# A change to a kernel

A Trainium2 kernel in raw Bass. Each change is traced through the code before it is run; then its result is given, and at the end why.

## The inputs

From the reference program:

~~~python
kernel_name = 'mk_decoder_postln_d4_seqx_r4_2deed3'
~~~

The reference program's inputs, by name, type and shape:

~~~text
x: float32 [4, 1024, 256]
ctx_1024: float32 [4, 77, 256]
fside_BxS2_0: float32 [4, 77]
L0_attn_W_qkv: float32 [768, 256]
L0_attn_b_qkv: float32 [768]
L0_attn_W_proj: float32 [256, 256]
L0_attn_b_proj: float32 [256]
L0_attn_s_act_qkv: float32 []
L0_attn_zp_act_qkv: float32 []
L0_attn_s_w_qkv: float32 [768]
L0_attn_zp_w_qkv: float32 [768]
L0_attn_s_attn: float32 []
L0_attn_zp_attn: float32 []
L0_attn_s_act_proj: float32 []
L0_attn_zp_act_proj: float32 []
L0_attn_s_w_proj: float32 [256]
L0_attn_zp_w_proj: float32 [256]
L0_xattn_Wq: float32 [256, 256]
L0_xattn_Wk: float32 [256, 256]
L0_xattn_Wv: float32 [256, 256]
L0_xattn_Wo: float32 [256, 256]
L0_ffn_wg: float32 [256, 8]
L0_ffn_w_gate: float32 [8, 256, 1024]
L0_ffn_w_down: float32 [8, 1024, 256]
L1_attn_Wq: float32 [256, 256]
L1_attn_bq: float32 [256]
L1_attn_Wk: float32 [256, 256]
L1_attn_bk: float32 [256]
L1_attn_Wv: float32 [256, 256]
L1_attn_bv: float32 [256]
L1_attn_q_scale: float32 [16]
L1_attn_q_bias: float32 [16]
L1_attn_k_scale: float32 [16]
L1_attn_k_bias: float32 [16]
L1_attn_v_scale: float32 [16]
L1_attn_v_bias: float32 [16]
L1_attn_Wo: float32 [256, 256]
L1_attn_bo: float32 [256]
L1_ffn_wqkv: float32 [2, 256, 1536]
L1_ffn_q_scale: float32 [2, 64]
L1_ffn_k_scale: float32 [2, 64]
L1_ffn_wo: float32 [2, 512, 256]
L1_ffn_ln_g: float32 [2, 256]
L1_ffn_ln_b: float32 [2, 256]
L1_ffn_w1: float32 [2, 256, 1364]
L1_ffn_b1: float32 [2, 1364]
L1_ffn_w2: float32 [2, 682, 256]
L1_ffn_b2: float32 [2, 256]
L2_attn_norm_w: float32 [256]
L2_attn_in_proj_w: float32 [1024, 256]
L2_attn_conv_w: float32 [512, 1, 4]
L2_attn_conv_b: float32 [512]
L2_attn_x_proj_w: float32 [96, 512]
L2_attn_dt_proj_w: float32 [512, 64]
L2_attn_dt_proj_b: float32 [512]
L2_attn_A_log: float32 [512, 16]
L2_attn_D: float32 [512]
L2_attn_out_proj_w: float32 [256, 512]
L2_xattn_W: float32 [256, 512]
L2_xattn_b: float32 [256]
L2_ffn_W_fc: float32 [1024, 256]
L2_ffn_W_proj: float32 [256, 1024]
L3_attn_Wq: float32 [256, 256]
L3_attn_bq: float32 [256]
L3_attn_Wk: float32 [256, 64]
L3_attn_bk: float32 [64]
L3_attn_Wv: float32 [256, 64]
L3_attn_bv: float32 [64]
L3_attn_Wc: float32 [64, 64]
L3_attn_We: float32 [64, 64]
L3_attn_Wo: float32 [256, 256]
L3_attn_bo: float32 [256]
L3_attn_gamma: float32 [256]
L3_attn_beta: float32 [256]
L3_xattn_Wq: float32 [256, 256]
L3_xattn_Wkv: float32 [256, 512]
L3_xattn_Wout: float32 [256, 256]
L3_xattn_bout: float32 [256]
L3_ffn_w_queries: float32 [256, 256]
L3_ffn_keys: float32 [4, 128, 2, 32]
L3_ffn_down_embed: float32 [4096, 256]
L3_ffn_up_embed: float32 [4096, 256]
L3_ffn_w_gate: float32 [512, 256]
L3_ffn_w_up: float32 [512, 256]
L3_ffn_w_down: float32 [256, 512]
~~~

## The kernel

This version passes the check below. Parts that the changes do not touch are left out, as marked.

~~~python
from contextlib import ExitStack, contextmanager
import concourse.bass as bass
from concourse import mybir
F32 = mybir.dt.float32
BF16 = mybir.dt.bfloat16
U32 = mybir.dt.uint32
U8 = mybir.dt.uint8
ALU = mybir.AluOpType
ACT = mybir.ActivationFunctionType
AX = mybir.AxisListType
P = 128
BATCH, SEQ, DIM = 4, 1024, 256
TOKENS = BATCH * SEQ
CTX = 77
FC = DIM // P
GROUP = 512
GROUPS = TOKENS // GROUP
HEADS, HEAD = 16, 16
SLOT = 32
PACK = P // SLOT
HGS = HEADS // PACK
PADDED = HEADS * SLOT
TILES = SEQ // P
# ... lines 24 to 167 left out
def centre_products(chip, weights, biases=()):
# ... lines 169 to 171 left out
    with ExitStack() as ctx:
        means = ctx.enter_context(sbuf(nc, "weight_means", [chunks[0].shape[0], len(chunks)], F32))
        bias_ps = ctx.enter_context(banks(nc, "bias_mean", [P, GROUP], F32))
        with step(nc, "bias_means dve_step") as (block, bias_means, dve_step):
# ... lines 176 to 183 left out
            def _(dve):
# ... lines 185 to 188 left out
                for n, chunk in enumerate(chunks):
                    then(nc.vector.tensor_scalar(chunk, chunk, means[:, n:n + 1], None, ALU.subtract))
                for n, bias in enumerate(biases):
# ... lines 192 to 203 left out
HALF_HEADS = P // HEAD
HALVES = SEQ // GROUP
PER_HALF = GROUP // P
def stack_parts(nc, sp, scratch, parts, stack, tokens, which, m, written, stacked, at):
# ... lines 208 to 210 left out
    for n, pair in enumerate(PAIRS):
        sp.dma_start(stack[n * HEAD:(n + 1) * HEAD, m * HALF_HEADS:(m + 1) * HALF_HEADS, 0:tokens],
                     scratch[pair[which], m * P:(m + 1) * P, 0:tokens].rearrange("(h r) t -> r h t", r=HEAD)).then_inc(stacked, 16)
def split_attention(chip, mode, params, key_bias=None, norm=None, quant=None):
    nc, io = chip.nc, chip.io
    w, wo, b_qk, v_bias, bo = params
    quantised, normed, causal, cross = (mode == m for m in ("quant", "normed", "causal", "cross"))
    own, context, maxed = not cross, cross or causal, not quantised
    extra = PARTS if cross or quantised else 0
    max_row = STACK + extra
    rows = max_row + (PARTS if maxed else 0)
    scale = quant[:, 3:4] if quantised else HEAD ** -0.5
# ... lines 223 to 231 left out
    slots = [(g, half, kt, off) for g in range(HGS) for half in range(HALVES) for kt, off in items(half)]
    last_slot = {(g, half): n for n, (g, half, _, _) in enumerate(slots)}
    diagonal = lambda half, kt: causal and kt is not None and kt >= PER_HALF * half
    def first_pass(g):
        out = []
        for qt in range(TILES):
            if context:
                out.append((qt, None, None))
            if own:
                out += [(qt, i, j) for i in range(PACK) for j in range(1 + qt // PER_HALF if causal else HALVES)]
        return out
    ring_kinds = ("project", "vproj", "vars", "spread", "max", "turn", "sums", "normal", "out", "out_mean", "out_var", "out_spread")
    stage_pieces = 1 if cross else HALVES * FC
    ring_banks, out_banks = (3, 1) if maxed and own else (2, HALVES)
    per_group = len(slots) // HGS
    def prepare(m, nx):
        out = [("stage", m, nx, piece) for piece in range(stage_pieces)] + ([("contexts", m, nx)] if context else [])
        for t in range(sides):
            out += [("project", m, nx, t, j) for j in range(HALVES)]
            out += [("squares", m, nx, t)] if normed else [("split", m, nx, t)]
        out += [("vproj", m, nx, j) for j in range(HALVES)] if own else []
        if normed:
            out += [("vars", m, nx, t) for t in range(sides)]
            out += [(kind, m, nx) for kind in ("vsquares", "vsum", "roots", "inverse", "wide")]
            for t in range(sides):
                out += [("spread", m, nx, t, j) for j in range(HALVES)] + [("split", m, nx, t)]
            out.append(("vaffine", m, nx))
        return out
# ... lines 260 to 266 stand in the diff
            steps = [("project", m, nx, 0, 0), ("project", m, nx, 0, 1), ("split", m, nx, 0), ("project", m, nx, 1, 0), ("project", m, nx, 1, 1),
                     ("split", m, nx, 1), ("vproj", m, nx, 0), ("vproj", m, nx, 1)]
            return where + list(zip((at + k for k in (2, 4, 5, 6, 8, 9, 11, 13)), steps))
        steps = [("project", m, nx, 0, 0), ("project", m, nx, 0, 1), ("project", m, nx, 1, 0), ("squares", m, nx, 0), ("project", m, nx, 1, 1),
# ... lines 271 to 285 stand in the diff
        places = 3 * per_group
        plan = {}
        def put(n, place, step_):
            plan.setdefault(3 * n + place, []).append(step_)
# ... lines 290 to 299 stand in the diff
            put(n + 4, 0 if quantised else 1, ("scaled", g, half))
        for g in range(HGS):
            target, nx = (g + 1) % HGS, (g + 1) // HGS
            jobs = first_pass(target) if maxed and (not nx or has_next) else []
            if not jobs:
                continue
            cost = lambda job: 0.2 + (PACK * CTX if job[1] is None else min(GROUP, (job[0] + 1) * P - job[2] * GROUP) if causal else GROUP) / 960
            last = places - 9
            base = places * g
# ... lines 309 to 316 left out
        if quantised:
            for steps in plan.values():
                steps.sort(key=lambda step_: {"scaled": 0, "normal": 2}.get(step_[0], 1))
        order = []
        for n in range(len(slots) + 5):
            live = n < len(slots)
# ... lines 323 to 326 left out
            order += [("values", n - 1)] if 0 < n <= len(slots) else []
            order += plan.get(3 * n + 2, [])
        return order
    def main_order(has_next):
        order, due, turned = [], {}, []
        sums_after, normal_after, at_once = (2, 4, 2 if maxed else 1) if own else (1, 2, len(prepare(0, 0)))
        for n, (g, half, kt, off) in enumerate(slots):
            s = n % per_group
            if s == 0:
                ahead = prepare(1, 0) if g == 0 else prepare(0, 1) if has_next and g == HGS // 2 else []
            target, nx = ((g + 1) % HGS, (g + 1) // HGS)
            jobs = first_pass(target) if maxed and (not nx or has_next) else []
            spread = max(1, per_group - 3)
# ... lines 340 to 343 left out
            while turned:
                order.append(("scaled",) + turned.pop(0))
# ... lines 346 to 349 left out
            if n:
                order.append(("values", n - 1))
                if last_slot[slots[n - 1][:2]] == n - 1:
                    order.append(("raw",) + slots[n - 1][:2])
                    due.setdefault(n + sums_after, []).append(("sums",) + slots[n - 1][:2])
                    done = slots[n - 1][:2]
                    due.setdefault(n + normal_after - (1 if own else 0), []).append(("den_wide",) + done)
                    due.setdefault(n + normal_after, []).append(("normal",) + done)
                    if not quantised:
                        due[n + normal_after].append(("scaled",) + done)
            order += take() + maxima(target, nx, share[cuts[1]:])
            late = [s_ for s_ in due.get(n + 1, []) if s_[0] == "normal"] if quantised else []
# ... lines 362 to 365 left out
            if jobs and s == min(spread, per_group - 1):
                order.append(("turn", target, nx))
        for n in sorted(due):
            order += due[n]
            if quantised:
                order += [("scaled",) + s_[1:] for s_ in due[n] if s_[0] == "normal"]
# ... lines 372 to 374 left out
    with ExitStack() as ctx:
# ... lines 376 to 378 left out
        joined = sb("joined_heads", [P, FC, SEQ])
        out_sq = sb("out_squares", [P, HALVES, FC, GROUP]) if own else None
# ... lines 381 to 389 left out
        stage = chip.z
# ... lines 391 to 444 left out
        def attend(order, b, b_next, b_before, s_ps, r_ps, o_ps):
            place = {}
            for step_ in order:
                place[step_] = sum(1 for other in place if other[0] == step_[0])
            ring = {step_: r for r, step_ in enumerate(s for s in order if s[0] in ring_kinds)}
# ... lines 450 to 456 left out
            with step(nc, "staged now_ready keys_loaded squares_ready v_squares v_summed roots_ready inverse_ready root_wide affine_ready v_scaled v_done "
# ... lines 458 to 464 left out
                stacked, heads_joined = (stacked_0, stacked_1), (joined_0, joined_1)
# ... lines 466 to 469 left out
                def split(eng, ops, then, step_):
# ... lines 471 to 474 left out
                    else:
                        eng.wait_ge(ring_read, ring[("project", m, nx, t, HALVES - 1)] + 1)
# ... lines 477 to 487 left out
                def _(pe):
# ... lines 489 to 502 left out
                    for step_ in order:
                        kind = step_[0]
                        if kind == "project":
                            _, m, nx, t, j = step_
                            out = ring_bank(step_)
                            pe.wait_ge(staged, stage_pieces * k_of(step_) + (1 if cross else FC * (j + 1)))
# ... lines 509 to 519 left out
                        elif kind == "vars":
                            _, m, nx, t = step_
                            out = ring_bank(step_)
                            pe.wait_ge(squares_ready, place[("squares", m, nx, t)] + 1)
# ... lines 524 to 534 left out
                        elif kind == "max":
# ... lines 536 to 539 left out
                            heads = range(PACK) if i is None else [i]
                            for i_ in heads:
                                h = PACK * g + i_
                                lhs = q_stack[0:max_row, h, qt * P:(qt + 1) * P]
                                if i is None:
# ... lines 545 to 553 left out
                        elif kind == "turn":
                            out = ring_bank(step_)
                            pe.wait_ge(top_ready, turns[step_] + 1)
                            nc.tensor.matmul(out[0:PARTS * PACK * TILES, 0:P], top_parts[:, :, :, :].rearrange("p a i q -> p (a i q)"),
                                             chip.id_bf[:, :], start=True, stop=True).then_inc(ring_ready, 1)
                        elif kind == "scores":
                            _, n, pair = step_
                            g, half, kt, off = slots[n]
                            e = 2 * n + pair
                            if n % per_group == 0 and pair == 0:
# ... lines 564 to 566 left out
                            if e >= 2:
                                pe.wait_ge(scores_read if quantised else probs_ready, e - 1)
                            for i in range(2):
                                h = PACK * g + 2 * pair + i
                                k_rows = CTX if kt is None else P
                                keys = keys_now[0:rows, h, :] if kt is None else k_stack[0:rows, h, kt * P:(kt + 1) * P]
# ... lines 573 to 579 left out
                        elif kind == "values":
                            n = step_[1]
                            g, half, kt, off = slots[n]
                            k_rows = CTX if kt is None else P
                            first, final = (kt, off) == items(half)[0], (kt, off) == items(half)[-1]
                            pe.wait_ge(probs_ready, 2 * n + 2)
                            if own and n == old_slots:
                                pe.wait_ge(ring_read, ring[("vproj", 1, 0, HALVES - 1)] + 1)
                                if normed:
                                    pe.wait_ge(v_done, place[("vaffine", 1, 0)] + 1)
                            if first and HALVES * g + half >= out_banks:
                                pe.wait_ge(raw_ready, HALVES * g + half - out_banks + 1)
                            for i in range(PACK):
                                h = PACK * g + i
                                vals = values_now[:, h, :] if kt is None else v[:, kt, h, :]
                                last = nc.tensor.matmul(o_ps[SLOT * i:SLOT * (i + 1), half % out_banks, off:GROUP], vals,
                                                        probs[0:k_rows, n % 2, i // 2, i % 2, off:GROUP], start=first, stop=final)
                            last.then_inc(outputs_added, 1)
# ... lines 598 to 604 stand in the diff
                            last.then_inc(ring_ready, 1)
# ... lines 606 to 611 stand in the diff
                        elif kind == "out_mean":
                            j = step_[1]
                            out = ring_bank(step_)
                            pe.wait_ge(ring_read, ring[("out", j, FC - 1)] + 1)
                            for c in range(FC):
                                last = nc.tensor.matmul(out, chip.c(C_MEAN), x_of(b_before, j, c), start=(c == 0), stop=(c == FC - 1))
                            last.then_inc(ring_ready, 1)
                        elif kind == "out_var":
                            j = step_[1]
# ... lines 621 to 624 left out
                                    last = nc.tensor.matmul(out[:, t:t + 1], out_sq[:, j, c, t * P:(t + 1) * P], chip.c(C_MEAN, 1), start=(c == 0), stop=(c == FC - 1))
                            last.then_inc(ring_ready, 1)
                        elif kind == "out_spread":
                            j = step_[1]
                            out = ring_bank(step_)
                            pe.wait_ge(out_inverse_ready, 1)
                            for t in range(PER_HALF):
                                last = nc.tensor.matmul(out[:, t * P:(t + 1) * P], chip.root[:, j, t:t + 1].to_broadcast((P, P)), chip.c(C_ID), start=True, stop=True)
                            last.then_inc(ring_ready, 1)
# ... lines 634 to 640 stand in the diff
                            last.then_inc(ring_ready, 1)
                @block.scalar
                def _(act):
                    for step_ in order:
                        kind = step_[0]
                        if kind == "stage" and not quantised:
                            _, m, nx, piece = step_
                            stage_free(act, step_)
                            if cross:
                                now = chip.xt[:, :, bass.ds(batch_of(nx) * SEQ, SEQ)].rearrange("p c (j t) -> p j c t", j=HALVES)
                                nc.scalar.activation(stage[:, :, :, :], now, ACT.Copy).then_inc(staged, 1)
                            else:
                                nc.scalar.activation(x(piece % FC, piece // FC), x_of(batch_of(nx), piece // FC, piece % FC), ACT.Copy).then_inc(staged, 1)
                        elif kind == "squares":
                            _, m, nx, t = step_
                            act.wait_ge(ring_read, ring[("project", m, nx, t, HALVES - 1)] + 1)
                            if k_of(step_):
                                before = prepared[k_of(step_) - 1]
                                act.wait_ge(ring_ready, ring[("spread",) + before + (sides - 1, HALVES - 1)] + 1)
                            nc.scalar.activation(squares[:, t, :], features[:, t, :], ACT.Square).then_inc(squares_ready, 1)
                        elif kind == "vsquares":
                            _, m, nx = step_
                            act.wait_ge(ring_read, ring[("vproj", m, nx, HALVES - 1)] + 1)
                            act.wait_ge(ring_ready, ring[("vars", m, nx, 0)] + 1)
                            nc.scalar.activation(squares[:, 0, :].rearrange("p (t h d) -> p t h d", t=TILES, d=HEAD), v[:, :, heads_of(m), 0:HEAD],
                                                 ACT.Square).then_inc(v_squares, 1)
                        elif kind == "roots":
                            _, m, nx = step_
                            act.wait_ge(ring_read, ring[("vars", m, nx, sides - 1)] + 1)
# ... lines 670 to 672 left out
                        elif kind == "wide":
                            _, m, nx = step_
                            act.wait_ge(inverse_ready, 2 * k_of(step_) + 2)
                            act.wait_ge(ring_ready, ring[("vars", m, nx, sides - 1)] + 1)
                            for t in range(sides):
                                nc.scalar.activation(wide_root[:, t, :].rearrange("p (n d) -> p n d", d=HEAD),
                                                     head_root[:, t, :, :].rearrange("p t (h o) -> p (t h) o", o=1).to_broadcast((P, TILES * HALF_HEADS, HEAD)),
                                                     ACT.Copy).then_inc(root_wide, 1)
                        elif kind == "scores":
                            _, n, pair = step_
                            g, half, kt, off = slots[n]
                            e = 2 * n + pair
                            k_rows = CTX if kt is None else P
                            if n >= 2:
                                act.wait_ge(outputs_added, n - 1)
                            dst = probs[0:k_rows, n % 2, pair, :, off:GROUP]
                            if quantised:
                                act.wait_ge(scores_read, e + 1)
                                nc.scalar.activation(dst, levels[:, e % 2, :, :], ACT.Exp, bias=quant[:, 4:5], scale=scale).then_inc(probs_ready, 1)
                            else:
                                act.wait_ge(scores_ready, e + 1)
                                nc.scalar.activation(dst, s_ps[0:k_rows, 2 * (e % 2):2 * (e % 2) + 2, off:GROUP], ACT.Exp,
                                                     scale=scale).then_inc(probs_ready, 1)
                        elif kind == "raw":
# ... lines 697 to 703 stand in the diff
                            j = step_[1]
                            act.wait_ge(ring_read, ring[("out_mean", j) if quantised else ("out", j, FC - 1)] + 1)
                            for c in range(FC):
                                nc.scalar.activation(out_sq[:, j, c, :], x_of(b_before, j, c), ACT.Square).then_inc(out_squared, 1)
                        elif kind == "out_root":
                            act.wait_ge(ring_read, ring[("out_var", HALVES - 1)] + 1)
                            nc.scalar.activation(chip.root[:, :, :], chip.root[:, :, :], ACT.Sqrt, bias=chip.eps[:, 0:1]).then_inc(out_root_ready, 1)
                        elif kind == "den_wide":
                            _, g, half = step_
                            act.wait_ge(ring_read, ring[("sums", g, half)] + 1)
                            nc.scalar.activation(wide_inverse[:, half % raws, :, :], inverse[:, half % raws, :].rearrange("p (n o) -> p n o", o=1)
                                                 .to_broadcast((P, PER_HALF * PACK, SLOT)), ACT.Copy).then_inc(wide_ready, 1)
                @block.vector
                def _(dve):
                    then = in_order(dve, dve_step)
                    tt, ts, copy = nc.vector.tensor_tensor, nc.vector.tensor_scalar, nc.vector.tensor_copy
                    for step_ in order:
                        kind = step_[0]
                        held = ("normal",) + step_[1:] if kind == "scaled" else step_
                        if held in ring and kind != "normal":
                            r = ring[held]
# ... lines 725 to 727 left out
                        if kind == "stage" and quantised:
                            _, m, nx, piece = step_
                            stage_free(dve, step_)
                            part = x(piece % FC, piece // FC)
                            fake_quant(nc, then, part, byte_room[:, 0:GROUP], x_of(batch_of(nx), piece // FC, piece % FC), quant[:, 8:11], part).then_inc(staged, 1)
                        elif kind == "project":
# ... lines 734 to 736 left out
                            factor = quant[:, 1:2] if quantised and t == 0 else 1.0
# ... lines 738 to 740 left out
                        elif kind == "vproj":
                            _, m, nx, j = step_
                            if nx and b is not None:
# ... lines 744 to 746 left out
                            if v_bias is None:
                                copy(out, rows_).then_inc(ring_read, 1)
                            else:
                                bias = v_bias[:, m * P:(m + 1) * P].rearrange("p (o h d) -> p o h d", o=1, d=HEAD).to_broadcast((P, PER_HALF, HALF_HEADS, HEAD))
                                tt(out, rows_, bias, ALU.add).then_inc(ring_read, 1)
                        elif kind == "vars":
                            t = step_[3]
                            copy(head_root[:, t, :, :], src[:, 0:TILES * HALF_HEADS].rearrange("p (t h) -> p t h", t=TILES)).then_inc(ring_read, 1)
# ... lines 755 to 757 left out
                        elif kind == "inverse":
# ... lines 759 to 764 left out
                            tt(every, every, value_root[:, :, :].rearrange("p t (h o) -> p t h o", o=1).to_broadcast((P, TILES, HALF_HEADS, HEAD)),
# ... lines 766 to 772 left out
                        elif kind == "max":
                            _, g, nx, qt, i, j = step_
                            if i is None:
# ... lines 776 to 781 left out
                        elif kind == "turn":
# ... lines 783 to 795 left out
                            copy(top_rows[:, :], src[0:PARTS * PACK * TILES, 0:P]).then_inc(ring_read, 1)
# ... lines 797 to 820 left out
                        elif kind == "out_spread":
                            j = step_[1]
                            for c in range(FC):
                                part = x_of(b_before, j, c)
# ... lines 825 to 828 left out
                        elif kind == "sums":
                            _, g, half = step_
                            nc.vector.reciprocal(inverse[:, half % raws, :], src[:, 0:PER_HALF * PACK]).then_inc(ring_read, 1)
                        elif kind == "scaled":
                            _, g, half = step_
                            out = ot[:, place[step_] % 2, :]
                            if place[step_] >= 2:
                                dve.wait_ge(heads_joined[place[step_] % 2], 16 * PACK * (place[step_] // 2))
                            tt(out, raw_out[:, half % raws, :], src, ALU.mult).then_inc(ring_read, 1)
                            if quantised:
# ... lines 839 to 841 left out
                def _(pool):
                    then = in_order(pool, pool_step)
                    tt, copy = nc.gpsimd.tensor_tensor, nc.gpsimd.tensor_copy
                    for step_ in order:
                        kind = step_[0]
                        if kind == "contexts":
                            _, m, nx = step_
                            if nx and b is not None:
# ... lines 850 to 857 left out
                        elif kind == "vaffine":
# ... lines 859 to 861 left out
                            wide = lambda n: norm[1][:, n, :].rearrange("p (o u d) -> p o u d", o=1, u=1).to_broadcast((P, TILES, HALF_HEADS, HEAD))
# ... lines 863 to 865 left out
                def _(sp):
                    for step_ in order:
                        kind = step_[0]
                        if kind == "contexts" and not cross:
                            _, m, nx = step_
                            if nx and b is not None:
                                sp.wait_ge(scores_ready, 2 * old_slots)
                            for n, pair in enumerate(PAIRS):
                                source = context_parts[pair[1], m * P:(m + 1) * P, bass.ds(batch_of(nx) * CTX, CTX)]
                                sp.dma_start(keys_now[n * HEAD:(n + 1) * HEAD, heads_of(m), :], source.rearrange("(h r) t -> r h t", r=HEAD)).then_inc(keys_loaded, 16)
                        elif kind == "split":
                            _, m, nx, t = step_
                            count = sides * k_of(step_) + t
                            if nx and b is not None:
# ... lines 880 to 882 left out
                        elif kind == "turn":
                            g = step_[1]
                            sp.wait_ge(ring_read, ring[step_] + 1)
                            sp.dma_start(top_dram.rearrange("p i (q n) -> (p i q) n", n=P), top_rows[:, :]).then_inc(top_written, 16)
                            sp.wait_ge(top_written, 16 * (turns[step_] + 1))
                            sp.dma_start(q_stack[max_row:rows, PACK * g:PACK * (g + 1), :], top_dram).then_inc(top_loaded, 16)
                        elif kind == "scaled":
                            _, g, half = step_
                            if quantised:
# ... lines 892 to 910 stand in the diff
        def batch(order, b, b_next, b_before=None, closes=True):
            with banks(nc, "scores", [P, 4, GROUP], F32) as s_ps, banks(nc, "ring", [P, ring_banks, GROUP], F32) as r_ps, \
                    banks(nc, "outputs", [P, out_banks, GROUP], F32) as o_ps:
                attend(order, b, b_next, b_before, s_ps, r_ps, o_ps)
            if b is not None and closes:
                with banks(nc, "norm_psum", [P, 8, GROUP], F32) as norm_ps:
                    add_norm(chip, [bass.ds(b * SEQ + j * GROUP, GROUP) for j in range(HALVES)], norm_ps,
                             product=(wo, lambda j, k: joined[:, k, j * GROUP:(j + 1) * GROUP]), bias=bo, zero_mean=not quantised)
        batch(first_order, None, 0)
# ... lines 920 to 928 left out
def context_stacks(chip, mode, params, key_bias, f, parts, scratch, keys_c, values_c):
# ... lines 930 to 932 left out
    with banks(nc, "context_psum", [P, 2 + BATCH, GROUP], F32) as ps, step(
# ... lines 934 to 956 left out
        def _(dve):
            then = in_order(dve, dve_step)
            jobs = []
            if key_bias is not None:
# ... lines 961 to 963 left out
            for n, (src, dst, ready) in enumerate(jobs):
# ... lines 965 to 974 left out
        def _(sp):
            if key_bias is not None:
# ... lines 977 to 991 left out
            if keys_c is not None:
                sp.wait_ge(stacked, 16 * (len(PAIRS) * FC + (HEADS if key_bias is not None else 0)))
# ... lines 994 to 1213 left out
def linear_chunks(chip, q_f, k_f, k_rows, v_rows, ot):
    nc = chip.nc
    with ExitStack() as ctx:
# ... lines 1217 to 1227 left out
        with step(nc, "products_ready masked_ready state_summed state_ready out_ready raw_ready sums_ready inverse_ready wide_ready spread_ready out_done dve_step") as (
# ... lines 1229 to 1231 left out
            def _(pe):
# ... lines 1233 to 1239 left out
                def outputs(c):
                    if c >= 2:
                        pe.wait_ge(raw_ready, c - 1)
# ... lines 1243 to 1255 left out
                def sums(c):
                    pe.wait_ge(raw_ready, c + 1)
# ... lines 1258 to 1263 left out
                def spread(c):
                    pe.wait_ge(wide_ready, c + 1)
# ... lines 1266 to 1281 left out
            def _(dve):
                then = in_order(dve, dve_step)
                keep = chip.c(C_KEEPT).rearrange("p (o n) -> p o n", o=1).to_broadcast((P, REPEAT, P))
                for c in range(TILES + 3):
# ... lines 1286 to 1303 left out
                    if 2 <= c <= TILES + 1:
                        i = c - 2
                        dve.wait_ge(sums_ready, i + 1)
                        if i >= 2:
                            dve.wait_ge(wide_ready, i - 1)
# ... lines 1309 to 1316 left out
            def _(act):
                for c in range(TILES + 2):
                    if c < TILES:
# ... lines 1320 to 1322 left out
                        nc.scalar.activation(raw[:, c % 2, :], out_ps[:, c % 2, :], ACT.Copy).then_inc(raw_ready, 1)
                    if 1 <= c <= TILES:
                        i = c - 1
                        act.wait_ge(inverse_ready, i + 1)
                        nc.scalar.activation(wide[:, i % 2, :, :], inverse[:, i % 2, :].rearrange("p (n o) -> p n o", o=1)
                                             .to_broadcast((P, KV_HEADS * REPEAT, SLOT)), ACT.Copy).then_inc(wide_ready, 1)
def context_mlp(chip):
    nc, io = chip.nc, chip.io
    with ExitStack() as ctx:
        rows = ctx.enter_context(sbuf(nc, "context_rows", [CTX, BATCH, DIM], F32))
        stage = ctx.enter_context(sbuf(nc, "context_stage", [P, FC, CTX], F32))
# ... lines 1334 to 1338 left out
        with nc.Fori(0, BATCH) as b:
            tok = lambda j: bass.ds(b * SEQ + j * GROUP, GROUP)
            with banks(nc, "hidden_psum", [P, 2, GROUP], F32) as ps, step(nc, "staged products_ready hidden_ready") as (
                    block, staged, products_ready, hidden_ready):
                @block.vector
                def _(dve):
                    nc.vector.tensor_copy(stage[:, :, :], chip.ctx_t[:, :, bass.ds(b * CTX, CTX)]).then_inc(staged, 1)
# ... lines 1346 to 1361 left out
def concat_context(chip):
    nc, io = chip.nc, chip.io
    with ExitStack() as ctx:
# ... lines 1365 to 1367 left out
        sums = sb("context_sums", [P, FC, BATCH])
# ... lines 1369 to 1372 left out
        with banks(nc, "shift_psum", [P, FC, BATCH], F32) as ps, step(nc, "sums_ready shift_ready dve_step") as (block, sums_ready, shift_ready, dve_step):
            @block.vector
            def _(dve):
                nc.vector.reduce_sum(sums[:, :, :], chip.ctx_t[:, :, :].rearrange("p c (b s) -> p c b s", b=BATCH), AX.X).then_inc(sums_ready, 1)
# ... lines 1377 to 1396 left out
def spiking_ffn(chip):
# ... lines 1398 to 1400 left out
    steps, beta, threshold = 5, 0.9, 1.0
    with ExitStack() as ctx:
# ... lines 1403 to 1410 left out
        def group(now, following):
            with step(nc, "h_ready relu_ready squared y_ready y_taken dve_step") as (block, h_ready, relu_ready, squared, y_ready, y_taken, dve_step):
# ... lines 1413 to 1436 left out
                if now is not None:
                    @block.vector
                    def _(dve):
# ... lines 1440 to 1444 left out
                        for s in range(1, steps):
                            before = y if s == 1 else mem
# ... lines 1447 to 1457 left out
EXPERTS, EXPERT_INNER = 8, 1024
CAPACITY = 2 * TOKENS // EXPERTS
TOKEN_TILES = TOKENS // P
ROUND_EXPERTS = 4
def token_rows(chip, rows, logits=None, gate_w=None):
    nc = chip.nc
    per = GROUP // P
    with ExitStack() as ctx:
        stage = ctx.enter_context(sbuf(nc, "token_stage", [P, FC, GROUP], F32))
        turn_ps = ctx.enter_context(banks(nc, "rows_psum", [P, per, DIM], F32))
        logit_ps = ctx.enter_context(banks(nc, "logits_psum", [P, per, EXPERTS], F32))
        with nc.Fori(0, GROUPS) as g, step(nc, "staged turned logits_ready copied") as (block, staged, turned, logits_ready, copied):
            @block.vector
            def _(dve):
                nc.vector.tensor_copy(stage[:, :, :], chip.xt[:, :, group_slice(g)]).then_inc(staged, 1)
# ... lines 1473 to 1503 left out
        slot = sb("slots", [P, 2, N])
# ... lines 1505 to 1576 left out
def expert_ffn(chip):
    nc, io = chip.nc, chip.io
    slots = EXPERTS * CAPACITY
# ... lines 1580 to 1582 left out
    with ExitStack() as ctx:
        sb = lambda name, shape, dt=F32: ctx.enter_context(sbuf(nc, name, shape, dt))
        place, scatter_to = sb("place", [P, 2, TOKEN_TILES], U32), sb("scatter_to", [P, 2, TOKEN_TILES], U32)
        gates = sb("gates", [P, 2, TOKEN_TILES])
        with ExitStack() as early:
# ... lines 1588 to 1606 left out
            with nc.Block() as block:
                @block.gpsimd
                def _(pool):
                    pool.wait_ge(zeroed, 16 * whole.shape[0])
                    for t in range(TOKEN_TILES):
                        for k in range(2):
                            nc.gpsimd.indirect_dma_start(
                                out=dispatched, out_offset=bass.IndirectOffsetOnAxis(ap=scatter_to[:, k, t:t + 1], axis=0),
                                in_=rows[:, t, :], in_offset=None, bounds_check=slots - 1, oob_is_err=False).then_inc(scattered, 16)
                    pool.wait_ge(scattered, 16 * 2 * TOKEN_TILES)
        with ExitStack() as mid:
# ... lines 1618 to 1627 left out
            with nc.Fori(0, EXPERTS // ROUND_EXPERTS) as round_, step(
# ... lines 1629 to 1632 left out
                every, first = range(ROUND_EXPERTS), round_ * ROUND_EXPERTS
                @block.sync
                def _(sp):
                    def fetch(e):
# ... lines 1637 to 1640 left out
                        sp.dma_start(taken[:, i, :, :], dispatched[bass.ds((first + e) * CAPACITY, CAPACITY), :].rearrange("(t p) d -> p t d", p=P)).then_inc(taken_loaded[i], 16)
                        sp.dma_start(w1[:, i, :, :], io["L0_ffn_w1"][bass.ds((first + e) * DIM, DIM), :].rearrange("(c p) f -> p c f", p=P)).then_inc(weights_loaded[i], 16)
                        sp.dma_start(w2[:, i, :, :], io["L0_ffn_w2"][bass.ds((first + e) * EXPERT_INNER, EXPERT_INNER), :].rearrange("(c p) d -> p c d", p=P)).then_inc(weights_loaded[i], 16)
                    fetch(0)
                    fetch(1)
                    for e in every:
                        sp.wait_ge(made_ready, tiles * (e + 1))
                        sp.dma_start(produced[bass.ds((first + e) * CAPACITY, CAPACITY), :].rearrange("(t p) d -> p t d", p=P), made[:, e % 2, :, :]).then_inc(stored[e % 2], 16)
# ... lines 1649 to 1707 left out
def combine(chip, ctx, produced, place, gates):
# ... lines 1709 to 1713 left out
    at = sb("place_now", [P, tiles, 2], U32)
# ... lines 1715 to 1717 left out
    def gather(g):
        def program(block, staged):
            @block.gpsimd
            def _(pool):
                nc.gpsimd.tensor_copy(at[:, :, :].rearrange("p t k -> p k t"), place[:, :, bass.ds(g * tiles, tiles)]).then_inc(staged, 1)
# ... lines 1723 to 1777 left out
        self.first = c % TILES == 0
# ... lines 1779 to 1799 left out
def window_attention(chip, layer, inner):
    nc, io = chip.nc, chip.io
    H2, HP, half, late = 2 * WIDE_HEADS, WIDE_HEADS // 2, WIDE // 2, 3
    oc = INNER // P
    with ExitStack() as ctx:
# ... lines 1805 to 1847 left out
        with step(nc, "shift_ready products_ready squares_ready sums_ready root_ready clipped inverse_ready values_ready normed sin_ready cos_ready qk_ready turned q_copied k_copied "
# ... lines 1849 to 1854 left out
            def _(pe):
                def spread(i):
# ... lines 1857 to 1860 left out
                    for pair in range(oc):
                        part, p = divmod(pair, HP // 2)
                        for m in range(2):
                            place = HP * part + 2 * m + p
# ... lines 1865 to 1867 left out
                def project(i):
# ... lines 1869 to 1871 left out
                    for n in range(3):
                        if n == 2:
                            if i.at_least(1):
                                pe.wait_ge(values_ready, i.count(1))
                            if i.at_least(3):
                                pe.wait_ge(wide_ready, i.count(1, -2))
# ... lines 1878 to 1907 left out
                def turn_probs(i, part):
# ... lines 1909 to 1919 left out
                    for n in range(2):
                        for m in range(2):
                            h = HP * part + 2 * n + m
                            place = HP * part + heads(part).index(h)
# ... lines 1924 to 1973 left out
            def _(act):
# ... lines 1975 to 1989 left out
                def iteration(tile):
                    now, one, two, three = (tile(lag) for lag in range(4))
                    if three:
# ... lines 1993 to 1995 left out
                        nc.scalar.activation(wide_den[:, :], side_ps, ACT.Copy).then_inc(wide_ready, 1)
# ... lines 1997 to 2025 left out
            def _(dve):
                tt, ts, copy, stt = nc.vector.tensor_tensor, nc.vector.tensor_scalar, nc.vector.tensor_copy, nc.vector.scalar_tensor_tensor
                def shift(i):
# ... lines 2029 to 2032 left out
                    before = shifted[:, i.c % 2, 1, 0:1]
                    if i.first:
                        nc.vector.memset(before, 0.0).then_inc(shift_ready, 1)
                    else:
                        copy(before, inner[:, 1, bass.ds(i.token - 1, 1)]).then_inc(shift_ready, 1)
# ... lines 2038 to 2072 left out
                def scale_out(i):
                    dve.wait_ge(wide_ready, i.count(1, 1))
# ... lines 2075 to 2137 left out
        after = sb("gated_after", [P, FC, TOKENS])
# ... lines 2139 to 2469 left out
def ssm_scan(chip, a, pick, states, u, dt, du_rows, b_rows, gate, per_feature):
    nc = chip.nc
    halves = SEQ // GROUP
    with ExitStack() as ctx:
        sb = lambda name, shape: ctx.enter_context(sbuf(nc, name, shape, F32))
        decay, state, term = (sb(n, [P, 2, SEQ]) for n in ("decay", "state", "term"))
        scaled = sb("added_rows", [P, 2, TILES, P])
# ... lines 2477 to 2480 left out
        half = lambda j: slice(j * GROUP, (j + 1) * GROUP)
        by_act = TILES - TURNED_BY_POOL
        with step(nc, "rows_by_act rows_by_pool out_spread decay_ready added_ready state_ready term_ready summed sums_read dve_step") as (
                block, rows_by_act, rows_by_pool, out_spread, decay_ready, added_ready, state_ready, term_ready, summed, sums_read, dve_step):
            @block.tensor
            def _(pe):
                def spread_out(i):
# ... lines 2488 to 2492 left out
                    last.then_inc(out_spread, 1)
# ... lines 2494 to 2539 left out
            def _(dve):
                then = in_order(dve, dve_step)
                def finish(c):
# ... lines 2543 to 2547 left out
                for i in range(total):
# ... lines 2549 to 2553 left out
                    dve.wait_ge(out_spread, i + 1)
# ... lines 2555 to 2578 left out
        b["stage"], b["q_t"] = sb("r_stage", [P, FC, GROUP]), sb("r_queries", [P, SIDES, GROUP])
# ... lines 2580 to 2582 left out
        b["sums"] = sb("r_sums", [P, RHEADS, TOP, TOP])
# ... lines 2584 to 2615 left out
def retrieval_step(chip, b, arrived, y_ps, now, following):
# ... lines 2617 to 2635 left out
    with ExitStack() as ctx:
# ... lines 2637 to 2639 left out
        with step(nc, "taken pair_ready gate_ready hidden_ready staged q_ready q_copied turned rows_ready sims_ready sims_copied sims_used "
# ... lines 2641 to 2670 left out
                            last = nc.tensor.transpose(rows_ps[:, t // 2, at:at + P], b["stage"][:, c, t * P:(t + 1) * P], chip.c(C_ID))
# ... lines 2672 to 2706 left out
            def _(act):
                if current:
                    nc.scalar.activation(b["rows_now"][:, :, :], b["rows_next"][:, :, :], ACT.Copy).then_inc(taken, 1)
                if ahead:
                    nc.scalar.activation(b["stage"][:, :, :], chip.xt[:, :, group_slice(following)], ACT.Copy).then_inc(staged, 1)
# ... lines 2712 to 2750 left out
            def _(dve):
# ... lines 2752 to 2778 left out
                def picked(t):
                    first, second = b["pos_f"][:, 0, :, :], b["pos_f"][:, 1, :, :]
# ... lines 2781 to 2836 left out
    half = np.arange(0, WIDE, 2, dtype=f)
# ... lines 2838 to 2961 left out
    half = DIM // 4
# ... lines 2963 to 3001 left out
~~~

## The check

Each version is built for the chip and then run in the instruction-level simulator with its race detector on. The run must end, and the outputs must be finite and agree with the reference within bounds. A version can fail by a data race, a semaphore race, a deadlock, NaN or inf, wrong values, a read of memory that it has not written, or a refusal by the build. The simulator fills memory that was never written with NaN and refuses most reads of bytes that still belong to an earlier tile. The race detector takes semaphore waits and drains, with what follows from them, as order. Queue order serves between TensorE's matmuls and transposes, except in the row-tile case below; on another engine it does not order a compute instruction's write after an earlier compute instruction's read, whatever the distance. It also counts as data races, when nothing orders them, two engines on one PSUM bank and 32-partition quadrant, reads included; two matmuls from different row tiles of one tiling mode into one bank and quadrant; and two Pool instructions in which different Q7 cores both read or both write the same 16 partitions, the cores being counted from each operand's start partition. A wait on an engine's compute instruction covers its earlier compute instructions. Most reads of SBUF or PSUM bytes last written under another tensor's name are refused, padding included.

## Change 1, to the kernel above

~~~diff
--- before.py
+++ after.py
@@ -260,7 +260,7 @@
     def maxima(g, nx, jobs):
         return [("max", g, nx) + job for job in jobs]
     def staggered(at, m, nx):
-        where = [(at + piece, ("stage", m, nx, piece)) for piece in range(stage_pieces)]
+        where = [(at + piece // 2, ("stage", m, nx, piece)) for piece in range(stage_pieces)]
         if context:
             where.append((at, ("contexts", m, nx)))
         if not normed:
@@ -271,15 +271,16 @@
                  ("vproj", m, nx, 0), ("squares", m, nx, 1), ("vars", m, nx, 0), ("vproj", m, nx, 1), ("vars", m, nx, 1), ("vsquares", m, nx),
                  ("vsum", m, nx), ("roots", m, nx), ("inverse", m, nx), ("wide", m, nx), ("spread", m, nx, 0, 0), ("spread", m, nx, 0, 1),
                  ("split", m, nx, 0), ("spread", m, nx, 1, 0), ("spread", m, nx, 1, 1), ("split", m, nx, 1), ("vaffine", m, nx)]
-        return where + list(zip((at + k for k in (2, 3, 5, 5, 6, 8, 8, 9, 11, 12, 12, 14, 16, 18, 20, 22, 23, 24, 25, 26, 27, 27)), steps))
+        return where + list(zip((at + k for k in (2, 3, 4, 5, 5, 6, 7, 7, 8, 9, 9, 11, 12, 14, 16, 17, 18, 18, 19, 20, 20, 20)), steps))
     def finishing():
-        where = [(1, ("out", 0, 0)), (2, ("out", 0, 1)), (4, ("out", 1, 0)), (5, ("out", 1, 1))]
-        later = 0
+        where = [(1, ("sums", -1, HALVES - 1)), (4, ("den_wide", -1, HALVES - 1)), (6 if quantised else 7, ("normal", -1, HALVES - 1)), (7, ("scaled", -1, HALVES - 1))]
+        at = 14
+        where += [(at + 3 * (FC * j + c), ("out", j, c)) for j in range(HALVES) for c in range(FC)]
         if quantised:
-            where += [(4, ("out_mean", 0)), (7, ("out_mean", 1))]
-            later = 2
-        return where + [(4 + later, ("out_squares", 0)), (7 + later, ("out_squares", 1)), (7 + later, ("out_var", 0)), (9 + later, ("out_var", 1)),
-                        (11 + later, ("out_root",)), (13 + later, ("out_inverse",)), (15 + later, ("out_spread", 0)), (16 + later, ("out_spread", 1))]
+            where += [(at + 5, ("out_mean", 0)), (at + 11, ("out_mean", 1))]
+            at += 2
+        return where + [(at + 5, ("out_squares", 0)), (at + 8, ("out_var", 0)), (at + 11, ("out_squares", 1)), (at + 14, ("out_var", 1)),
+                        (at + 16, ("out_root",)), (at + 18, ("out_inverse",)), (at + 20, ("out_spread", 0)), (at + 22, ("out_spread", 1))]
     dve_cost = {"project": 0.75, "vproj": 0.7, "vars": 0.25, "vsum": 1.2, "inverse": 2.7, "spread": 1.45, "sums": 0.2, "scaled": 0.7,
                 "out": 0.75, "out_mean": 1.4, "out_var": 0.2, "out_inverse": 0.2, "out_spread": 1.4}
     def own_order(has_next, finish):
@@ -290,10 +291,12 @@
         if finish:
             for place, step_ in finishing():
                 put(0, place, step_)
-        for place, step_ in staggered(6 if finish else 3, 1, 0) + (staggered(3 * (HGS // 2 * per_group) + 3, 0, 1) if has_next else []):
+        for place, step_ in staggered(1, 1, 0) + (staggered(3 * (HGS // 2 * per_group) + 1, 0, 1) if has_next else []):
             put(0, place, step_)
         for (g, half), n in last_slot.items():
             put(n + 1, 2, ("raw", g, half))
+            if has_next and n == len(slots) - 1:
+                break
             put(n + 2, 2, ("sums", g, half))
             put(n + 3, 1, ("den_wide", g, half))
             put(n + 3 if quantised else n + 4, 2 if quantised else 1, ("normal", g, half))
@@ -598,7 +601,8 @@
                         elif kind == "sums":
                             _, g, half = step_
                             out = ring_bank(step_)
-                            pe.wait_ge(raw_ready, HALVES * g + half + 1)
+                            if g >= 0:
+                                pe.wait_ge(raw_ready, HALVES * g + half + 1)
                             for t in range(PER_HALF):
                                 last = nc.tensor.matmul(out[:, t * PACK:(t + 1) * PACK], raw_out[:, half % raws, t * P:(t + 1) * P],
                                                         chip.c(C_DEN)[:, 0:P:SLOT], start=True, stop=True)
@@ -606,6 +610,8 @@
                         elif kind == "out":
                             _, j, c = step_
                             out = ring_bank(step_)
+                            if j == HALVES - 1 and c == 0:
+                                pe.wait_ge(heads_joined[0], 16 * PACK)
                             for k in range(FC):
                                 last = nc.tensor.matmul(out, wo[:, k, c * P:(c + 1) * P], joined[:, k, j * GROUP:(j + 1) * GROUP], start=(k == 0), stop=(k == FC - 1))
                             last.then_inc(ring_ready, 1)
@@ -634,7 +640,7 @@
                         elif kind == "normal":
                             _, g, half = step_
                             out = ring_bank(step_)
-                            pe.wait_ge(wide_ready, HALVES * g + half + 1)
+                            pe.wait_ge(wide_ready, place[("den_wide", g, half)] + 1)
                             for t in range(PER_HALF):
                                 spread = wide_inverse[:, half % raws, t * PACK:(t + 1) * PACK, :].rearrange("p h r -> p (h r)")
                                 last = nc.tensor.transpose(out[:, t * P:(t + 1) * P], spread, chip.c(C_ID))
@@ -697,7 +703,7 @@
                             _, g, half = step_
                             act.wait_ge(outputs_added, last_slot[(g, half)] + 1)
                             before = raw_index(step_) - raws
-                            if before >= 0:
+                            if ("normal", before // HALVES, before % HALVES) in ring:
                                 act.wait_ge(ring_read, ring[("normal", before // HALVES, before % HALVES)] + 1)
                             nc.scalar.activation(raw_out[:, half % raws, :], o_ps[:, half % out_banks, :], ACT.Copy).then_inc(raw_ready, 1)
                         elif kind == "out_squares":
@@ -892,19 +898,20 @@
                                 sp.wait_ge(scaled_ready, place[step_] + 1)
                             else:
                                 sp.wait_ge(ring_read, ring[("normal", g, half)] + 1)
-                            if b_before is not None and not place[step_]:
+                            if b_before is not None and (g, half) == (0, 0):
                                 sp.wait_ge(ring_ready, ring[("out", HALVES - 1, FC - 1)] + 1)
                             for i in range(PACK):
                                 at = (PACK * g + i) % HALF_HEADS * HEAD
-                                sp.dma_start(joined[at:at + HEAD, PACK * g // HALF_HEADS, half * GROUP:(half + 1) * GROUP],
+                                sp.dma_start(joined[at:at + HEAD, PACK * (g % HGS) // HALF_HEADS, half * GROUP:(half + 1) * GROUP],
                                              ot[SLOT * i:SLOT * i + HEAD, place[step_] % 2, :]).then_inc(heads_joined[place[step_] % 2], 16)
                     for m, nx in prepared:
                         sp.wait_ge(stacked[m], 16 * len(PAIRS) * sides)
                     if context and not cross:
                         sp.wait_ge(keys_loaded, 16 * len(PAIRS) * len(prepared))
                     joins = sum(1 for s in order if s[0] == "scaled")
-                    for now_joined in heads_joined if joins else ():
-                        sp.wait_ge(now_joined, 16 * PACK * joins // 2)
+                    for first, now_joined in enumerate(heads_joined):
+                        if joins > first:
+                            sp.wait_ge(now_joined, 16 * PACK * ((joins + 1 - first) // 2))
                     made = sum(1 for s in order if s[0] == "turn")
                     if made:
                         sp.wait_ge(top_loaded, 16 * made)
~~~

### Trace

1. Hunks in order.
 - `staggered`: stage places become `at + piece // 2`; the normed offsets are compressed.
 - `finishing`: adds `sums`, `den_wide`, `normal`, `scaled` for group -1, half 1; moves `out*` to place 14 and later.
 - `own_order`: the preparations start at 1 rather than 6/3; the last half's steps are dropped when `has_next`.
 - PE `sums`: the `raw_ready` wait applies only for `g >= 0`.
 - PE `out`: new wait `heads_joined[0] >= 16 * PACK`.
 - PE `normal`: `wide_ready` counted by `place`.
 - ACT `raw`: the `ring_read` wait depends on ring membership.
 - SP `scaled`: old-out guard on `(0, 0)`, `g % HGS` in the `joined` index, and final counts for odd joins.

2. Stage places. Pieces 0..3 fall at at, at, at+1, at+1. The first project is at at+2 and needs `FC * (0 + 1)` = 2 pieces; the second needs 4, and is at at+4 (plain) or at+3 (normed). All pieces precede both. The body of `stage_free` is left out; pieces keep their relative order. Closed.

3. Does the normed `zip` lose a step? The new tuple has 22 numbers, as the old one did, and never decreases. `put` appends, so list order survives inside equal places. Closed.

4. Does the earlier next-batch preparation overtake old readers? With 16 slots per group it starts at 3·32+1 = 97. `sp.wait_ge(scores_ready, 2 * old_slots)` guards the keys. Slots 0..31 have their scores before place 96. `values` 31 is emitted before place 98, and the first vproj is at about 103 (normed) or 108 (plain). Causal `contexts` lands at its start place, just before the last old `values` in the order, but it runs on SP and Pool, and no PE step up to that `values` needs its result. No cycle.

5. Who carries the dropped half? For `has_next` the loop puts `raw` for (3,1) and then breaks, so `raw_out[:, half % raws]` is written by ACT in batch b. In batch b+1 `finishing` emits `sums` (-1,1) at 1. `raw_out` carries the same name, and the `sums` code reads it at `half % raws`, the same index. `o_ps` is read by ACT before the batch closes its banks.
 `raw_ready` of the new block does not count that raw, and the `g >= 0` guard leaves that wait out. Ordering across batches rests on the end of the `step` block, whose lines are left out. The last batch has `has_next` false, so it keeps its own four steps before `add_norm`. The lines that pair orders with batches are left out; the old `out` steps already depended on the same finish pairing.

6. Ring order: `ring_read` is a count, so DVE must increment in ring order, and `normal` is credited only at `scaled`. Can another ring step come between? Non-quantised: both at place 7, put consecutively before the staggered ones. Quantised: `normal` at 6 is sorted last, `scaled` at 7 is sorted first, and only scores lie between. For (0,0): normed at place 34, `out_spread` 0 is put earlier by `finishing`, then `normal` and `scaled` together; quantised 32 and 33 behave likewise. Closed by the sort and the put order.

7. Counts in `normal`. `place[("den_wide", -1, 1)]` is 0, so the wait is 1; (0,0) waits 2. In `main_order`, `den_wide` steps are appended in slot order, so `place` matches that engine's increments. Closed.

8. Reuse of `raw_out`. With two buffers, `raw` (0,1) would get `before` = 1-2 = -1; with one, `raw` (0,0) gets 0-1 = -1; either way -1//2 = -1 and -1%2 = 1, so the key is ("normal", -1, 1). ACT waits `ring_read` past its consumer, `scaled` (-1,1). That DVE instruction waited for `ring_ready` of `normal`, which lies behind PE `sums`. Both readers are covered. In the first batch the key is absent and no reader exists.

9. Reuse of `inverse` and `wide_inverse`. DVE `sums` (0,0) rewrites `inverse` after PE `sums` (0,0), which follows PE `normal` (-1,1), which waited for `den_wide` (-1,1). ACT `den_wide` (0,0) waits `ring_read` of `sums` (0,0), hence comes after the PE transposes of `normal` (-1,1). The Trainium skill states that MATMULs start and complete in program order, so the chain holds.

10. `joined` addresses. For g=-1, `(PACK * g + i) % HALF_HEADS` = (-4+i)%8 = 4+i, partitions 64 to 127 in steps of 16. `PACK * (g % HGS) // HALF_HEADS` = 12//8 = 1. Group 3 gives the same slice, tokens 512..1023. The old expression would have given -1; the modulo repairs that index.

11. Does `out` read `joined` too early? `out` (0,·) reads tokens 0..511, finished in the previous batch by (3,0) and its end waits. `out` (1,0) waits `heads_joined[0] >= 64`. `scaled` (-1,1) has place 0 and issues PACK = 4 DMAs of 16 each on that semaphore. `out` (1,1) follows on PE. Could place 2 meet that wait? Its DVE write waits `heads_joined[0] >= 64` first, so its DMAs cannot start before. The skill warns that two DMAs sharing a semaphore can satisfy an intermediate count; here the wait is for all four in full, with no others outstanding on that semaphore. Closed.

12. Overwriting `joined`. `scaled` (0,0) is the first of the new batch's joins; its SP wait is for `out` (1,1). That is at place 23, against `scaled` (0,0) at 33/34, or 25 in causal mode if half 0 has five slots. Later joins follow on SP. The join (-1,1) skips the guard rightly, since `out` (1,·) must wait for it.

13. Deadlock question: does every new wait look back in `order`? sums 1, den_wide 4, normal 6/7, scaled 7, out(1,0) 20, out(1,1) 23. Before SP reaches the join it may stand in `split` or `contexts` of m=1, which need only projections and nothing from `out`. The statistics: `out_mean` 19 and 25 follow out 17 and 23; squares 19/21, var 22/24, squares 25/27, var 28/30, root 30/32, inverse 32/34, spread 34/36. All look back.

14. End counts. First batch: 7 joins give 4 and 3; middle: 8 give 4 and 4; last: 9 give 5 and 4. `(joins + 1 - first) // 2` yields exactly these, and `ot` reuse `place // 2` agrees. The old `joins // 2` form would have been wrong for 7.

15. Maxima placement uses left-out lines that may weigh `plan`. Appending `max` at a place leaves `normal` and `scaled` adjacent. Nothing printed breaks.

16. Weighing. No fault is found in the printed lines. The riskiest new access is PE's `out` (1,·) reading the late `joined` half, closed by `pe.wait_ge(heads_joined[0], 16 * PACK)`; next is the reuse of `raw_out`, closed by the ring-membership wait. The remaining doubt is in the left-out batch pairing. The forecast is a pass.

Verdict before the run: it passes the check (chance of passing: 82 in 100).

### Result

The version passed the check.

## Why change 1 passed

A near version deadlocked:

~~~text
DeadlockException: Deadlock detected!
simulate(): machine quiescent with 45 timeline(s) still parked — deadlock:
  core 0 I-2621: parked on SemWait { wait: SyncWait { sync_type: semaphore, id: 200, ant_name: Some("scores_read"), wait_mode: sem_ge_imm, wait_value: Some(7), wait_reg: None }, receive_overhead_ns: 29 }
  core 0 I-3529: parked on SemWait { wait: SyncWait { sync_type: semaphore, id: 200, ant_name: Some("scores_read"), wait_mode: sem_ge_imm, wait_value: Some(7), wait_reg: None }, receive_overhead_ns: 8 }
[cut]
~~~

From that version to this one:

~~~diff
--- before.py
+++ after.py
@@ -274,5 +274,5 @@
         return where + list(zip((at + k for k in (2, 3, 4, 5, 5, 6, 7, 7, 8, 9, 9, 11, 12, 14, 16, 17, 18, 18, 19, 20, 20, 20)), steps))
     def finishing():
-        where = [(1, ("sums", -1, HALVES - 1)), (4, ("den_wide", -1, HALVES - 1)), (7, ("normal", -1, HALVES - 1)), (7, ("scaled", -1, HALVES - 1))]
+        where = [(1, ("sums", -1, HALVES - 1)), (4, ("den_wide", -1, HALVES - 1)), (6 if quantised else 7, ("normal", -1, HALVES - 1)), (7, ("scaled", -1, HALVES - 1))]
         at = 14
         where += [(at + 3 * (FC * j + c), ("out", j, c)) for j in range(HALVES) for c in range(FC)]
~~~

The easiest break was the order of `normal` and `scaled` for group -1 in quantised mode. `own_order` sorts each place with `{"scaled": 0, "normal": 2}.get(step_[0], 1)`. The line `(6 if quantised else 7, ("normal", -1, HALVES - 1))` puts PE's `normal` one place before `scaled`, so the sort cannot swap them.

The near version put both at 7. The sort then gives `scaled`, the project step at 1 + 6 = 7, and `normal`. `scaled` takes the ring entry of `normal` through `held`, yet stands before that project, whose ring entry is earlier. The ring counts assume reads in ring order, and that order is broken.

The message fits a Vector stream stopped there. `scores_read` never reaches 7, so score pass e = 6 is missing; that pass belongs to slot 3, and place 7 lies in slot 2. ACT waits `e + 1`, so one parked instruction is likely ACT at e = 6; a PE wait of `e - 1` for 7 would be e = 8. The Vector engine's own park is cut and the wait lines of `held` are left out, so the exact cycle is not pinned. The rule is the code's: one emitted order drives every engine, and ring counts need its ring reads in sequence.

On a chip. No chip run of this version is shown, and a pass in the simulator leaves that open.

The trace in hindsight. The forecast was right. Step 6 decided it: it recounted the quantised places as 6 and 7 and applied the sort keys, which is exactly what the near version lacked. Step 8's "With two buffers" rests on `raws` and `raw_index`, which are left out, and step 5's batch pairing and block-end ordering rest on left-out lines too. Step 6's "only scores lie between" also leans on left-out emission lines. The pass settles, for the simulator, the open doubts of steps 5 and 15: batch pairing and maxima placement.

To carry over. When a schedule change puts a producer and its consumer into one place, apply any later sort of that place by hand, in every mode, and check that the consumer's ring position still follows the ring steps before it.
